# Sign scaling of the second spectral-weight half moved from ScalarE to GpSimd, with the forward width transform and its read-out placed earlier

A Trainium2 kernel in raw Bass, reviewed for correctness before it was run.

## The reference

~~~python
import numpy as np
import jax
import jax.numpy as jnp
def _softmax(x, axis=-1):
    return jax.nn.softmax(x, axis=axis)
def _gelu(x):
    return jax.nn.gelu(x, approximate=True)
def _silu(x):
    return jax.nn.silu(x)
def _sigmoid(x):
    return jax.nn.sigmoid(x)
def _layernorm(x, axis=-1, eps=1e-05):
    m = jnp.mean(x, axis=axis, keepdims=True)
    v = jnp.var(x, axis=axis, keepdims=True)
    return (x - m) / jnp.sqrt(v + eps)
def _scatter_add(tgt, idx, src, axis=0):
    return tgt.at[idx].add(src)
def _segment_sum(src, seg, n):
    return jax.ops.segment_sum(src, seg, n)
kernel_name = 'mk_vit_tower_d1_tok_img256_r4_f01844'
def setup_inputs(seed: int=0):
    np.random.seed(seed)
    _w = jnp.asarray
    def _rec_inputs():
        import jax
        import jax.numpy as jnp
        _rk = jax.random.key(seed)
        x = -0.000596345 + 1.00056 * jax.random.normal(jax.random.fold_in(_rk, 1), (128, 64, 64, 3), jnp.float32)
        return x
    x = _rec_inputs()
    def _L0_tok_setup():
        import jax, jax.numpy as jnp
        import numpy as np
        B, H, W = (16, 64, 64)
        WIDTH, LAYERS, M1, M2 = (32, 4, 12, 12)
        EPS = 1e-05
        def layer_norm(x, g, b):
            mu = jnp.mean(x, axis=-1, keepdims=True)
            var = jnp.mean((x - mu) ** 2, axis=-1, keepdims=True)
            return (x - mu) * jax.lax.rsqrt(var + EPS) * g + b
        def gelu(x):
            return jax.nn.gelu(x, approximate=False)
        def spectral_conv(x, w1, w2):
            b, c, h, w = x.shape
            x_ft = jnp.fft.rfft2(x)
            out_ft = jnp.zeros((b, w1.shape[1], h, w // 2 + 1), dtype=x_ft.dtype)
            out_ft = out_ft.at[:, :, :M1, :M2].set(jnp.einsum('bixy,ioxy->boxy', x_ft[:, :, :M1, :M2], w1))
            out_ft = out_ft.at[:, :, -M1:, :M2].set(jnp.einsum('bixy,ioxy->boxy', x_ft[:, :, -M1:, :M2], w2))
            return jnp.fft.irfft2(out_ft, s=(h, w))
        key = jax.random.key(seed)
        ks = jax.random.split(key, 16)
        scale = 1.0 / (WIDTH * WIDTH)
        d = {'x': jax.random.normal(ks[0], (B, H, W, 3), jnp.float32), 'fc0_w': jax.random.normal(ks[1], (3, WIDTH), jnp.float32) * 0.5, 'fc0_b': jnp.zeros((WIDTH,), jnp.float32), 'ln0_g': jnp.ones((WIDTH,), jnp.float32), 'ln0_b': jnp.zeros((WIDTH,), jnp.float32), 'w1r': jax.random.uniform(ks[2], (LAYERS, WIDTH, WIDTH, M1, M2), jnp.float32) * scale, 'w1i': jax.random.uniform(ks[3], (LAYERS, WIDTH, WIDTH, M1, M2), jnp.float32) * scale, 'w2r': jax.random.uniform(ks[4], (LAYERS, WIDTH, WIDTH, M1, M2), jnp.float32) * scale, 'w2i': jax.random.uniform(ks[5], (LAYERS, WIDTH, WIDTH, M1, M2), jnp.float32) * scale, 'conv_w': jax.random.normal(ks[6], (LAYERS, WIDTH, WIDTH), jnp.float32) * (1.0 / np.sqrt(WIDTH)), 'conv_b': jnp.zeros((LAYERS, WIDTH), jnp.float32), 'ln_g': jnp.ones((LAYERS, WIDTH), jnp.float32), 'ln_b': jnp.zeros((LAYERS, WIDTH), jnp.float32), 'fc1_w': jax.random.normal(ks[7], (WIDTH, 128), jnp.float32) * (1.0 / np.sqrt(WIDTH)), 'fc1_b': jnp.zeros((128,), jnp.float32), 'fc2_w': jax.random.normal(ks[8], (128, 64), jnp.float32) * (1.0 / np.sqrt(128)), 'fc2_b': jnp.zeros((64,), jnp.float32), 'fc3_w': jax.random.normal(ks[9], (64, 1), jnp.float32) * (1.0 / np.sqrt(64)), 'fc3_b': jnp.zeros((1,), jnp.float32)}
        return d
    _L0_tok_all = _L0_tok_setup()
    _L0_tok_in = {k: v for k, v in _L0_tok_all.items() if k in ('fc0_w', 'fc0_b', 'ln0_g', 'ln0_b', 'w1r', 'w1i', 'w2r', 'w2i', 'conv_w', 'conv_b', 'ln_g', 'ln_b', 'fc1_w', 'fc1_b', 'fc2_w', 'fc2_b', 'fc3_w', 'fc3_b')}
    del _L0_tok_all
    def _L0_attn_setup():
        import jax, jax.numpy as jnp
        import numpy as np
        EMBED_DIM = 64
        BATCH = 2
        SEQ = 256
        key = jax.random.key(seed)
        ks = jax.random.split(key, 9)
        d = EMBED_DIM
        s = 1.0 / np.sqrt(d)
        return {'x': jax.random.normal(ks[0], (BATCH, SEQ, d), dtype=jnp.float32), 'Wq': jax.random.uniform(ks[1], (d, d), jnp.float32, -s, s), 'bq': jax.random.uniform(ks[2], (d,), jnp.float32, -s, s), 'Wk': jax.random.uniform(ks[3], (d, d), jnp.float32, -s, s), 'bk': jax.random.uniform(ks[4], (d,), jnp.float32, -s, s), 'Wv': jax.random.uniform(ks[5], (d, d), jnp.float32, -s, s), 'bv': jax.random.uniform(ks[6], (d,), jnp.float32, -s, s), 'Wo': jax.random.uniform(ks[7], (d, d), jnp.float32, -s, s), 'bo': jax.random.uniform(ks[8], (d,), jnp.float32, -s, s)}
    _L0_attn_all = _L0_attn_setup()
    _L0_attn_in = {k: v for k, v in _L0_attn_all.items() if k in ('Wq', 'bq', 'Wk', 'bk', 'Wv', 'bv', 'Wo', 'bo')}
    del _L0_attn_all
    def _L0_ffn_setup():
        import jax, jax.numpy as jnp
        import numpy as np
        E = 8
        K = 2
        D = 64
        H = 128
        DOUT = 64
        EPS = 1e-05
        key = jax.random.key(seed)
        ks = jax.random.split(key, 9)
        s = 0.02
        return {'x': jax.random.normal(ks[0], (4, 2048, D), jnp.float32), 'gamma': 1.0 + 0.05 * jax.random.normal(ks[1], (D,), jnp.float32), 'beta': 0.05 * jax.random.normal(ks[2], (D,), jnp.float32), 'Wr': 0.01 * jax.random.normal(ks[3], (D, E), jnp.float32), 'br': jnp.zeros((E,), jnp.float32), 'W1': s * jax.random.normal(ks[4], (E, D, H), jnp.float32), 'b1': s * jax.random.normal(ks[5], (E, H), jnp.float32), 'W2': s * jax.random.normal(ks[6], (E, H, DOUT), jnp.float32), 'b2': s * jax.random.normal(ks[7], (E, DOUT), jnp.float32)}
    _L0_ffn_all = _L0_ffn_setup()
    _L0_ffn_in = {k: v for k, v in _L0_ffn_all.items() if k in ('gamma', 'beta', 'Wr', 'br', 'W1', 'b1', 'W2', 'b2')}
    del _L0_ffn_all
    return {'x': x, 'L0_tok_fc0_w': _L0_tok_in['fc0_w'], 'L0_tok_fc0_b': _L0_tok_in['fc0_b'], 'L0_tok_ln0_g': _L0_tok_in['ln0_g'], 'L0_tok_ln0_b': _L0_tok_in['ln0_b'], 'L0_tok_w1r': _L0_tok_in['w1r'], 'L0_tok_w1i': _L0_tok_in['w1i'], 'L0_tok_w2r': _L0_tok_in['w2r'], 'L0_tok_w2i': _L0_tok_in['w2i'], 'L0_tok_conv_w': _L0_tok_in['conv_w'], 'L0_tok_conv_b': _L0_tok_in['conv_b'], 'L0_tok_ln_g': _L0_tok_in['ln_g'], 'L0_tok_ln_b': _L0_tok_in['ln_b'], 'L0_tok_fc1_w': _L0_tok_in['fc1_w'], 'L0_tok_fc1_b': _L0_tok_in['fc1_b'], 'L0_tok_fc2_w': _L0_tok_in['fc2_w'], 'L0_tok_fc2_b': _L0_tok_in['fc2_b'], 'L0_tok_fc3_w': _L0_tok_in['fc3_w'], 'L0_tok_fc3_b': _L0_tok_in['fc3_b'], 'L0_attn_Wq': _L0_attn_in['Wq'], 'L0_attn_bq': _L0_attn_in['bq'], 'L0_attn_Wk': _L0_attn_in['Wk'], 'L0_attn_bk': _L0_attn_in['bk'], 'L0_attn_Wv': _L0_attn_in['Wv'], 'L0_attn_bv': _L0_attn_in['bv'], 'L0_attn_Wo': _L0_attn_in['Wo'], 'L0_attn_bo': _L0_attn_in['bo'], 'L0_ffn_gamma': _L0_ffn_in['gamma'], 'L0_ffn_beta': _L0_ffn_in['beta'], 'L0_ffn_Wr': _L0_ffn_in['Wr'], 'L0_ffn_br': _L0_ffn_in['br'], 'L0_ffn_W1': _L0_ffn_in['W1'], 'L0_ffn_b1': _L0_ffn_in['b1'], 'L0_ffn_W2': _L0_ffn_in['W2'], 'L0_ffn_b2': _L0_ffn_in['b2']}
def reference(x, L0_tok_fc0_w, L0_tok_fc0_b, L0_tok_ln0_g, L0_tok_ln0_b, L0_tok_w1r, L0_tok_w1i, L0_tok_w2r, L0_tok_w2i, L0_tok_conv_w, L0_tok_conv_b, L0_tok_ln_g, L0_tok_ln_b, L0_tok_fc1_w, L0_tok_fc1_b, L0_tok_fc2_w, L0_tok_fc2_b, L0_tok_fc3_w, L0_tok_fc3_b, L0_attn_Wq, L0_attn_bq, L0_attn_Wk, L0_attn_bk, L0_attn_Wv, L0_attn_bv, L0_attn_Wo, L0_attn_bo, L0_ffn_gamma, L0_ffn_beta, L0_ffn_Wr, L0_ffn_br, L0_ffn_W1, L0_ffn_b1, L0_ffn_W2, L0_ffn_b2):
    import jax
    import jax.numpy as jnp
    def _L0_tok_ref(x, fc0_w, fc0_b, ln0_g, ln0_b, w1r, w1i, w2r, w2i, conv_w, conv_b, ln_g, ln_b, fc1_w, fc1_b, fc2_w, fc2_b, fc3_w, fc3_b):
        import jax, jax.numpy as jnp
        import numpy as np
        B, H, W = (16, 64, 64)
        WIDTH, LAYERS, M1, M2 = (32, 4, 12, 12)
        EPS = 1e-05
        def layer_norm(x, g, b):
            mu = jnp.mean(x, axis=-1, keepdims=True)
            var = jnp.mean((x - mu) ** 2, axis=-1, keepdims=True)
            return (x - mu) * jax.lax.rsqrt(var + EPS) * g + b
        def gelu(x):
            return jax.nn.gelu(x, approximate=False)
        def spectral_conv(x, w1, w2):
            b, c, h, w = x.shape
            x_ft = jnp.fft.rfft2(x)
            out_ft = jnp.zeros((b, w1.shape[1], h, w // 2 + 1), dtype=x_ft.dtype)
            out_ft = out_ft.at[:, :, :M1, :M2].set(jnp.einsum('bixy,ioxy->boxy', x_ft[:, :, :M1, :M2], w1))
            out_ft = out_ft.at[:, :, -M1:, :M2].set(jnp.einsum('bixy,ioxy->boxy', x_ft[:, :, -M1:, :M2], w2))
            return jnp.fft.irfft2(out_ft, s=(h, w))
        h = layer_norm(x @ fc0_w + fc0_b, ln0_g, ln0_b)
        h = jnp.transpose(h, (0, 3, 1, 2))
        for i in range(LAYERS):
            w1 = w1r[i] + 1j * w1i[i]
            w2 = w2r[i] + 1j * w2i[i]
            x1 = spectral_conv(h, w1, w2)
            x2 = jnp.einsum('bchw,oc->bohw', h, conv_w[i]) + conv_b[i][None, :, None, None]
            h = x1 + x2
            h = jnp.transpose(h, (0, 2, 3, 1))
            h = layer_norm(h, ln_g[i], ln_b[i])
            if i < LAYERS - 1:
                h = gelu(h)
            h = jnp.transpose(h, (0, 3, 1, 2))
        h = jnp.transpose(h, (0, 2, 3, 1))
        h = gelu(h @ fc1_w + fc1_b)
        h = gelu(h @ fc2_w + fc2_b)
        h = h @ fc3_w + fc3_b
        return h[..., 0]
    def _L0_attn_ref(x, Wq, bq, Wk, bk, Wv, bv, Wo, bo):
        import jax, jax.numpy as jnp
        import numpy as np
        EMBED_DIM = 64
        BATCH = 2
        SEQ = 256
        d = x.shape[-1]
        Q = x @ Wq.T + bq
        K = x @ Wk.T + bk
        V = x @ Wv.T + bv
        diff = Q[:, :, None, :] - K[:, None, :, :]
        dist = jnp.sqrt(jnp.sum(diff * diff, axis=-1))
        attn = jax.nn.softmax(-dist / jnp.sqrt(jnp.float32(d)), axis=-1)
        attended = jnp.einsum('bqk,bkd->bqd', attn, V)
        return attended @ Wo.T + bo
    def _L0_ffn_ref(x, gamma, beta, Wr, br, W1, b1, W2, b2):
        import jax, jax.numpy as jnp
        import numpy as np
        E = 8
        K = 2
        D = 64
        H = 128
        DOUT = 64
        EPS = 1e-05
        mu = jnp.mean(x, axis=-1, keepdims=True)
        var = jnp.mean(jnp.square(x - mu), axis=-1, keepdims=True)
        xn = (x - mu) * jax.lax.rsqrt(var + EPS) * gamma + beta
        logits = jnp.einsum('bsd,de->bse', xn, Wr) + br
        top_vals, top_idx = jax.lax.top_k(logits, K)
        w = jax.nn.softmax(top_vals, axis=-1)
        w_full = jnp.einsum('bsk,bske->bse', w, jax.nn.one_hot(top_idx, E, dtype=w.dtype))
        y = jnp.zeros(x.shape[:-1] + (DOUT,), x.dtype)
        for e in range(E):
            h = jax.nn.gelu(jnp.einsum('bsd,dh->bsh', xn, W1[e]) + b1[e], approximate=False)
            y_e = jnp.einsum('bsh,hd->bsd', h, W2[e]) + b2[e]
            y = y + y_e * w_full[..., e, None]
        return y
    h = _L0_tok_ref(x, L0_tok_fc0_w, L0_tok_fc0_b, L0_tok_ln0_g, L0_tok_ln0_b, L0_tok_w1r, L0_tok_w1i, L0_tok_w2r, L0_tok_w2i, L0_tok_conv_w, L0_tok_conv_b, L0_tok_ln_g, L0_tok_ln_b, L0_tok_fc1_w, L0_tok_fc1_b, L0_tok_fc2_w, L0_tok_fc2_b, L0_tok_fc3_w, L0_tok_fc3_b)
    h = h + _L0_attn_ref(_layernorm(h, axis=-1), L0_attn_Wq, L0_attn_bq, L0_attn_Wk, L0_attn_bk, L0_attn_Wv, L0_attn_bv, L0_attn_Wo, L0_attn_bo)
    h = h + _L0_ffn_ref(_layernorm(h, axis=-1), L0_ffn_gamma, L0_ffn_beta, L0_ffn_Wr, L0_ffn_br, L0_ffn_W1, L0_ffn_b1, L0_ffn_W2, L0_ffn_b2)
    return h
_drawn_inputs = setup_inputs
def setup_inputs(seed=0):
    import zlib
    import numpy as np
    out = dict(_drawn_inputs(seed))
    spreads = {'L0_tok_fc0_b': (0.0, 0.1),
     'L0_tok_ln0_g': (1.0, 0.2),
     'L0_tok_ln0_b': (0.0, 0.1),
     'L0_tok_conv_b': (0.0, 0.1),
     'L0_tok_ln_g': (1.0, 0.2),
     'L0_tok_ln_b': (0.0, 0.1),
     'L0_tok_fc1_b': (0.0, 0.1),
     'L0_tok_fc2_b': (0.0, 0.1),
     'L0_ffn_br': (0.0, 0.1)}
    factors = {'L0_tok_w1r': 8.0,
     'L0_tok_w1i': 22.735,
     'L0_tok_w2r': 25.283,
     'L0_tok_w2i': 24.374,
     'L0_attn_Wq': 8.0,
     'L0_attn_bq': 22.969,
     'L0_attn_Wk': 7.484,
     'L0_attn_bk': 24.677,
     'L0_ffn_gamma': 8.0,
     'L0_ffn_beta': 8.0,
     'L0_ffn_b1': 8.0}
    for name, (base, spread) in spreads.items():
        noise = np.random.default_rng([zlib.crc32(name.encode()), seed]).standard_normal(out[name].shape)
        drawn = base * np.exp(spread * noise) if base else spread * noise
        out[name] = jnp.asarray(drawn.astype(out[name].dtype))
    for name, factor in factors.items():
        out[name] = (out[name] * factor).astype(out[name].dtype)
    return out
~~~

## The kernel before

This version passed the check below.

Parts that the change does not touch are left out, as marked.

~~~python
import concourse.bass as bass
from concourse import mybir
from contextlib import ExitStack
B, HH, WW, CH, LAYERS, M = 128, 64, 64, 32, 4, 12
QUADS = B // 4
KX = M + 1
MODES = KX * M
COMP = 4
EPS = 1e-5
F1, F2 = 128, 64
OCH = 4
ROUNDS = 2 * (CH // OCH)
PARTS = ((0, 4), (4, 3), (7, 3), (10, 3))
LOW_K = 7
RUN = KX * CH
NEWTON = 9
D, E, H = 64, 8, 128
PAIRS = 8
STEPS = B // 2 // PAIRS
STORED = ("stem", "layer")
MIXED = ("layer", "head")
def vit_tower(nc, x, p, cst, out, scratch):
    f32, i32, f32r = mybir.dt.float32, mybir.dt.int32, mybir.dt.float32r
    ALU, ACT, AX = mybir.AluOpType, mybir.ActivationFunctionType, mybir.AxisListType
    xmodes, ymodes, hstore, tok, fc0_rows = scratch
    ctx = ExitStack()
    with ctx:
        def sb(name, shape, dt=f32):
            return ctx.enter_context(nc.sbuf_tensor(name, shape, dt))
        def sem(name):
            return ctx.enter_context(nc.semaphore(name))
# ... lines 32 to 52 left out
        with nc.sbuf_tensor("mix_room", [128, 5120], f32) as mix_room:
# ... lines 54 to 78 left out
        c_inh = sb("c_inh", [128, 64])
        c_sign = sb("c_sign", [128, 8])
        conv_bd = sb("conv_bd", [128, LAYERS, 128])
        conv_now = sb("conv_now", [128, 128])
# ... lines 83 to 86 left out
        g_now = sb("g_now", [128, 2])
        fc1_w = sb("fc1_w", [128, F1])
        fc1_b = sb("fc1_b", [128, 1])
        fc2_w = sb("fc2_w", [128, F2])
        fc2_b = sb("fc2_b", [128, 1])
        fc3_w = sb("fc3_w", [128, 32])
        fc3_b = sb("fc3_b", [128, 1])
        def bank(name, shape=[128, 512]):
            return ctx.enter_context(nc.psum_tensor(name, shape, f32))
        ps_y, ps_t1, ps_t2 = bank("ps_y", [128, 2, 512]), bank("ps_t1"), bank("ps_t2")
        ps_s, ps_f = bank("ps_s", [128, 2, 512]), bank("ps_f", [128, 2, 512])
        ps = [ps_y[:, 0, :], ps_y[:, 1, :], ps_t1[:, :], ps_t2[:, :]]
        s = {n: sem(n) for n in (
            "const_in", "const_zero", "fc0_center", "fc0_copied", "fc0_stored", "fc0_placed", "conv_center", "conv_placed",
            "pads_zero", "fc1_shift", "x_loaded", "x_ready", "x_turned", "x_copied", "conv_ready", "g_ready", "bias_ready",
            "h_loaded0", "h_loaded1", "h_stored0", "h_stored1", "y_loaded", "xmodes_stored", "ymodes_stored",
            "y_done", "sq_done", "y_read", "ss_done", "norm_step", "xhat_done", "t1_done", "act_done", "t2_done",
            "px_done", "f_done", "tw_done", "fw_done", "fw_read", "xout_done", "iw_done", "iw_read",
            "x_low", "x_high", "first_low", "first_high", "mix_done", "mix_sum", "mix_read", "w_raw", "w_zero", "w_scaled", "w_added",
            "xt_done", "fc1_done", "g1_done", "fc2_done", "g2_done", "fc3_done", "tok_done", "tok_stored0", "tok_stored1")}
        h_loaded = [s["h_loaded0"], s["h_loaded1"]]
        h_stored = [s["h_stored0"], s["h_stored1"]]
        tok_stored = [s["tok_stored0"], s["tok_stored1"]]
        x_half = [s["x_low"], s["x_high"]]
        x_first = [s["first_low"], s["first_high"]]
        primed = []
        def wait(eng, name, value):
            if isinstance(value, int) and value <= 0:
                return
            which = s[name] if isinstance(name, str) else name
            eng.wait_ge(which, value + sum(start for other, start in primed if other is which))
        def then(eng, name, value):
            wait(eng, name, value)
            if not isinstance(value, int):
                eng.nop(nofuse=True)
        def modes_wanted(half, seq, chunk, ph):
            return KX * (seq - 1) + (LOW_K if half == 0 else KX), 16 * (QUADS * ph + 8 * chunk + 8)
        def modes_part(half, chunk, c):
# ... lines 125 to 129 left out
            return [(dst.rearrange("p (s i) m -> p i s m", i=2)[:, image],
                     src[c].rearrange("p (s i) m -> p i s m", i=2)[:, 1 - image, :, m0:m1]) for image in range(2)]
        def weight_views(slot, cols):
            dst = wslot[:, M:MODES, slot, cols].rearrange("p (k m) o -> p o k m", m=M)
            return dst, w2_raw[:, :, :].rearrange("p o (k m) -> p o k m", m=M)[:, :, ::-1, :]
        block = ctx.enter_context(nc.Block())
        LAST = QUADS * LAYERS
        def quads(eng, body, unroll=False):
# ... lines 138 to 149 left out
            def begin(ph, old, kind):
                for q in range(2):
                    body(QUADS * ph + q, q, kind, old if q == 0 else kind, old, kind, ph, part=q, chunk=2, seq=4 * ph - 2)
            def second(ph, kind):
                for q in range(2, 8):
                    chunk, part = 2 + q // 4, q % 4
# ... lines 156 to 188 left out
        TOK = PAIRS * 128
# ... lines 190 to 221 left out
        DVE_STEPS = 70
# ... lines 223 to 242 left out
        def attention_sync(sp):
# ... lines 244 to 260 left out
            wait(sp, a["stored"], 32 * STEPS)
        def attention_pool(pool):
            wait(pool, "mix_done", KX * 4 * LAYERS)
            nc.gpsimd.memset(ones, 1.0).then_inc(a["ones"], 1)
        def y_of(odd, both):
            return ps_f if both and odd else ps_y
# ... lines 267 to 381 left out
        def attention_scalar(act):
            af = nc.scalar.activation
            act.wait_ge(a["const"], a_consts[0])
            af(q_b2, q_b, ACT.Copy, scale=-2.0).then_inc(a["qb2"], 1)
            act.wait_ge(a["qb2"], 1)
            def experts(i, t0, t1):
# ... lines 388 to 395 left out
            def keep_sum(i, c):
                wait(act, a["down"], (2 * i + c + 1) * E)
                wait(act, a["yt"], i)
                af(y_t[:, 512 * c:512 * c + 512], ps[3][0:D, :], ACT.Copy).then_inc(a["yc"], 1)
            def attention(it, both):
                if both:
                    experts(it - 1, 0, 3)
                act.wait_ge(a["nrmt"], it + 1)
                af(nrm_t, f_flat[0:D, :], ACT.Copy).then_inc(a["nrmtc"], 1)
                if both:
                    experts(it - 1, 3, 4)
# ... lines 407 to 416 left out
                act.wait_ge(a["dm"], it + 1)
                af(prob, d2, ACT.Exp, scale=-1.0 / D ** 0.5).then_inc(a["p"], 1)
                if both:
                    experts(it - 1, 5, 6)
                act.wait_ge(a["pt"], it + 1)
                af(prob_t, s_flat[0:D, :], ACT.Copy).then_inc(a["ptc"], 1)
                if both:
                    experts(it - 1, 6, 7)
                act.wait_ge(a["at"], it + 1)
                af(att_t, f_flat[0:D, :], ACT.Copy).then_inc(a["atc"], 1)
                if both:
                    experts(it - 1, 7, 2 * E)
                act.wait_ge(a["featt"], it + 1)
                wait(act, a["down"], 2 * E * it)
                af(feat_t[0:D, :], f_flat[0:D, :], ACT.Copy).then_inc(a["feattc"], 1)
                af(feat_t[D:2 * D, :], f_flat[0:D, :], ACT.Copy).then_inc(a["fcopy"], 1)
                act.wait_ge(a["ex"], it + 1)
                af(expw, mask, ACT.Exp).then_inc(a["exc"], 1)
                act.wait_ge(a["wt"], it + 1)
                af(w_t, f_flat[0:E, :], ACT.Copy)
                af(w_hl[0:E, :], f_flat[0:E, :], ACT.Copy).then_inc(a["wtc"], 1)
            run_steps(act, attention, experts)
        def attention_vector(dve, newton):
# ... lines 440 to 446 left out
            def experts(i, t0, t1):
                for t in range(t0, t1):
                    dve.wait_ge(a["g"], i * 2 * E + t + 1)
                    dve.wait_ge(a["bc"], i * 2 * E + t + 1)
                    wait(dve, a["down"], i * 2 * E + t - 1)
                    v_.tensor_tensor(hidw[t % 2], hid[t % 2], ps[2][:, :], ALU.mult).then_inc(a["gw"], 1)
            def low_weights(i):
                dve.wait_ge(a["wtc"], i + 1)
# ... lines 455 to 461 left out
            def attention(it, both):
# ... lines 463 to 467 left out
                def norm(dst, src, t):
# ... lines 469 to 475 left out
                    if both and t is not None:
                        experts(it - 1, t + 1, t + 2)
                    v_.tensor_scalar(a_var, a_var, 1.0 / D, EPS, ALU.mult, ALU.add).then_inc(a["step"], 1)
                    newton(dve, a["step"], it * DVE_STEPS + c[0] + 1, a_rs, a_nt, a_var)
                    c[0] += 12
# ... lines 481 to 500 left out
                link(v_.reciprocal(a_rs, a_var))
                v_.tensor_tensor(groups(pnorm), groups(prob), spread(a_rs), ALU.mult).then_inc(a["pn"], 1)
                if both:
                    experts(it - 1, 5, 9)
# ... lines 505 to 532 left out
                link(v_.reciprocal(a_rs, a_var))
                v_.tensor_tensor(groups(wfull, E), groups(wfull, E), spread(a_rs, E), ALU.mult).then_inc(a["w"], 1)
                wait(dve, a["stored"], 32 * it)
                link(v_.tensor_copy(o_tok, h_res))
# ... lines 537 to 552 left out
        def _(sp):
# ... lines 554 to 616 left out
            def store_tok(n, q, j):
                then(sp, "tok_done", 4 * (n - LAST) + 2 * j + 2)
                for wh in range(2):
                    for pr in range(2):
                        r = 32 * (2 * wh + pr)
                        sp.dma_start(tok[bass.ds(4 * q + 2 * j, 2), 2 * pr:2 * pr + 2, 512 * wh:512 * wh + 512].rearrange("i r n -> r i n"),
                                     t_w[r:r + 2, j, :].rearrange("p (i n) -> p i n", i=2)).then_inc(tok_stored[j], 16)
            def body(n, q, front, back1, back2, nxt, ph, part=None, chunk=None, seq=None, mixed=0, slots=None):
                known = isinstance(q, int)
                q1, q2 = ((q - 1) % QUADS, (q - 2) % QUADS) if known else (q - 1, q - 2)
# ... lines 627 to 653 left out
            attention_sync(sp)
        @block.gpsimd
        def _(pool):
            for which, start in primed:
                pool.sem_inc(which, start)
            for t in (fc3_w[:, :], fc0_bd, conv_bd[:, :, :], y_kt[:, :, :]):
                nc.gpsimd.memset(t, 0.0)
            nc.gpsimd.memset(one_row[:, :], 1.0)
            nc.gpsimd.memset(x_cur, 1.0).then_inc(s["const_zero"], 1)
            pool.wait_ge(s["const_in"], consts[0])
            def load_raw(l, rnd, slots):
                parts = "riir" if slots[0] == 0 else "irri"
                o0, done = rnd * OCH % CH, l * ROUNDS + rnd
                then(pool, "w_added", 2 * done)
                for c, part in enumerate(parts):
                    rows = slice(32 * c, 32 * c + 32)
                    for dst, src in ((w1_raw, p[f"tok_w1{part}"]), (w2_raw, p[f"tok_w2{part}"])):
                        pool.dma_start(dst[rows, :, :].rearrange("p o m -> p (o m)"),
                                       src[bass.ds(l, 1), :, o0:o0 + OCH].rearrange("l i o k m -> (l i) (o k m)")
                                       ).then_inc(s["w_raw"], 16)
                if rnd == 0:
                    then(pool, "mix_done", KX * 4 * l)
                    nc.gpsimd.memset(wslot[:, M * M:MODES, :, :], 0.0).then_inc(s["w_zero"], 1)
            def add_weights(n, l, rnd, slot, second):
                o0, done = rnd * OCH % CH, l * ROUNDS + rnd
                then(pool, "xhat_done", 8 * n + 2 + 2 * second)
                then(pool, "w_scaled", 2 * done + 1 + second)
                view, rev = weight_views(slot, slice(o0, o0 + OCH))
                nc.gpsimd.tensor_tensor(view, view, rev, ALU.add).then_inc(s["w_added"], 1)
            def load_first(ph, half, c):
                mixed, stored = modes_wanted(half, 4 * ph, 0, ph)
                then(pool, "mix_done", mixed)
                then(pool, "xmodes_stored", stored)
                for dst, src in modes_part(half, 0, c):
                    pool.dma_start(dst, src).then_inc(x_first[half], 16)
            def load_part(half, seq, chunk, ph):
                mixed, stored = modes_wanted(half, seq, chunk, ph)
                then(pool, "mix_done", mixed)
                then(pool, "xmodes_stored", stored)
                for c in range(COMP):
                    for dst, src in modes_part(half, chunk, c):
                        pool.dma_start(dst, src).then_inc(x_half[half], 16)
            def store_part(part, seq, chunk):
                k0, kn = PARTS[part]
                then(pool, "mix_read", KX * seq + k0 + kn)
                dst = ymodes[8 * chunk:8 * chunk + 8].rearrange("q p n -> (q p n)").rearrange(
                    "(i g t k o) -> t i g k o", i=32, g=3 * COMP, t=4, k=KX)
                for t in range(4):
                    pool.dma_start(dst[t][:, :, k0:k0 + kn, :].rearrange("i g k o -> i g (k o)"),
                                 y_st[32 * t:32 * t + 32, :, 0:kn, :].rearrange("p g k o -> p g (k o)")
                                 ).then_inc(s["ymodes_stored"], 16)
            def order_x(m):
                wait(pool, "xmodes_stored", 16 * m)
                then(pool, "fw_read", m + 1)
                for sx in range(2):
                    src = fw_sb[:, RUN * sx:RUN * sx + RUN].rearrange("p (k r) -> p k r", r=32)[:, :, 0:2 * M]
                    last = nc.gpsimd.tensor_copy(x_out[:, 2 * sx:2 * sx + 2, :, :], src.rearrange("p k (a m) -> p a k m", a=2))
                last.then_inc(s["xout_done"], 1)
            def body(n, q, front, back1, back2, nxt, ph, part=None, chunk=None, seq=None, mixed=0, slots=None):
                source = ph if chunk in (0, 1) else ph - 1
                if part == 0 and chunk != 0:
# ... lines 715 to 731 left out
        def _(pe):
# ... lines 733 to 792 left out
            def turn_out(unit, kind, k, wh, tok_before):
                wait(pe, "xhat_done", unit + 1)
                wait(pe, "act_done", unit if kind in STORED else 8 * LAST)
                if kind == "head":
                    wait(pe, "xt_done", unit - 8 * LAST)
# ... lines 798 to 808 left out
            def fwd_h(m, j, to, mixed, iw_count, fw_count, y_count):
# ... lines 810 to 821 left out
                last.then_inc(s["f_done"], 1)
            def fwd_w(m, iw_count, g1_count):
                then(pe, "tw_done", 2 * m + 2)
                then(pe, "g1_done", g1_count)
# ... lines 826 to 835 left out
            def mix(part, chunk, seq, ph, k, count, tw_count, to, free):
                k0 = PARTS[part][0]
                if k == 0 and part == 0 and chunk == 0:
                    pe.wait_ge(s["w_added"], 2 * ROUNDS * (ph + 1))
                    pe.wait_ge(s["bias_ready"], ph + 1)
                if k == 0 and part in (0, 2):
# ... lines 842 to 846 left out
                wait(pe, "y_read" if to is ps_y else "g1_done", free)
                wait(pe, "mix_read", KX * seq + k0 + k)
                for b in range(count):
                    kx = k0 + k + b
                    half = 0 if kx < LOW_K else 1
                    for g in range(3):
                        for t in range(4):
# ... lines 854 to 857 left out
                            if mode == 0:
                                mm(to[0:32, b, 0:32], one_row[:, :], bias_now[:, :], start=False, stop=True)
                    last.then_inc(s["mix_done"], 1)
            def fc1(v, wh, iw_count, mixed):
                pe.wait_ge(s["xt_done"], v + 1)
                wait(pe, "g1_done", 2 * v - 1)
                wait(pe, "tw_done", 2 * LAST)
                wait(pe, "iw_read", iw_count)
                wait(pe, "mix_read", mixed)
                for i in range(2):
                    r = slice(32 * i, 32 * i + 32)
# ... lines 869 to 891 left out
            def body(n, q, front, back1, back2, nxt, ph, part=None, chunk=None, seq=None, mixed=0, slots=None):
# ... lines 893 to 895 left out
                for k in range(4):
# ... lines 897 to 928 left out
                    elif front is not None:
# ... lines 930 to 932 left out
                        if k == 0:
                            fwd_h(n - 2, 1, ps_s, 0, 2 * i + 1, 0, 0)
                        if k == 2:
                            fwd_h(n - 1, 0, ps_s, 0, 0, n - 1, 0)
                        if k % 2 == 0:
                            wait(pe, "mix_read", mixed)
                            inv_h(n, k, True)
                        if k == 1:
                            inv_w(n, 1, 0, 2 * n - 2, ps_s)
                        if k == 3 and nxt in MIXED:
                            inv_w(n + 1, 0, 0, 2 * n - 1, ps_s)
                        if visit is not None:
                            mix(*visit, ps_y, 2 * (4 * n + k))
                        conv(k, 0, True)
                    if back1 in STORED:
                        turn_back(turned - 1, k, 1)
                    if kind is not None:
                        turn_out(turned + 1, kind, (k + 1) % 4, 1, 0)
                    if front in MIXED:
                        conv(k, 1, True)
                    if k == 1 and back2 in STORED and both:
                        fwd_w(n - 2, 2 * i + 2, 0)
                    if k == 1 and back2 in STORED and front == "stem":
                        fwd_w(n - 2, 0, 0)
                    if k == 2 and nxt in MIXED and front == "stem":
                        inv_w(n + 1, 0, n - 1, 0, ps_s)
            def head_slot(n, k, pair, turned, front, back2, kind, nxt, mixed, visit):
                i, v, opening = n - QUADS, 2 * pair, isinstance(pair, int) and pair == 0
                if front is None:
                    iw_count = 2 * LAST
                else:
                    iw_count = 2 * i + (1 if k == 0 else 3 if k == 3 and nxt in MIXED else 2)
                iw_later = iw_count + (1 if (k == 0 and front in MIXED) or (k == 2 and nxt in MIXED) else 0)
                fw_head[0] = LAST if back2 not in STORED else (LAST - 1 if k < 1 else LAST)
                if k == 1 and back2 in STORED:
                    fwd_w(n - 2, 2 * i + 2, 4 * pair)
                fc1(v, 0, iw_count, mixed)
                if not opening:
                    fc2(v - 1, 1)
                    turn_out(turned - 1, "head", k, 1, pair - 1)
# ... lines 973 to 1000 left out
        def _(act):
# ... lines 1002 to 1015 left out
            def keep_y(unit, k, wh, of):
                wait(act, "t1_done", unit - 7)
                af(y_sb[2 * k + wh], of[:, wh, :], ACT.Copy).then_inc(s["y_read"], 1)
            def px(unit, k, wh, half):
                act.wait_ge(s["t2_done"], unit + 1)
                wait(act, "f_done", half)
                af(h_px[2 * (k % 2) + wh], ps_t2[:, :], ACT.Copy).then_inc(s["px_done"], 1)
            def gelu(unit, m, k, wh, kind):
                act.wait_ge(s["t1_done"], unit + 1)
                if k % 2 == 0 and wh == 0:
                    wait(act, h_stored[k // 2], 16 * m)
                at = 512 * (2 * (k % 2) + wh)
                af(h_new[k // 2][:, at:at + 512], ps_t1[:, :], ACT.Identity if kind == "stem" else ACT.Gelu,
                   bias=g_now[:, 1:2], scale=g_now[:, 0:1]).then_inc(s["act_done"], 1)
            def g1(v, half):
                act.wait_ge(s["fc1_done"], 2 * v + half + 1)
                wait(act, "fc2_done", 2 * v + half - 1)
                src = (ps_s if half else ps_f)[:, :, :].rearrange("p a n -> p (a n)")
                af(h_new[0][:, 1024 * half:1024 * half + 1024], src, ACT.Gelu, bias=fc1_b[:, :]).then_inc(s["g1_done"], 1)
            def g2(v, pair, wh, pr):
                act.wait_ge(s["fc2_done"], 2 * v + pr + 1)
                wait(act, "fc3_done", pair)
                af(gelu2[2 * wh + pr], ps_t2[:, :], ACT.Gelu, bias=fc2_b[:, :]).then_inc(s["g2_done"], 1)
            def sign_w1(l, rnd, o, slot):
                done = l * ROUNDS + rnd
                wait(act, "w_raw", 128 * done + 128)
                wait(act, "w_zero", l + 1)
                af(wslot[:, 0:M * M, slot, o].rearrange("p m o -> p o m"), w1_raw[:, :, :], ACT.Copy,
                   scale=c_sign[:, slot:slot + 1])
            def sign_w2(l, rnd, slot, second):
                if second:
                    wait(act, "w_added", 2 * (l * ROUNDS + rnd) + 1)
                af(w2_raw[:, :, :], w2_raw[:, :, :], ACT.Copy, scale=c_sign[:, 4 + slot:5 + slot]).then_inc(s["w_scaled"], 1)
            def body(n, q, front, back1, back2, nxt, ph, part=None, chunk=None, seq=None, mixed=0, slots=None):
                starts = isinstance(q, int) and q == 0
                if starts and front in MIXED:
                    act.wait_ge(s["y_done"], 8 * n)
                    af(conv_now[:, :], conv_bd[:, bass.ds(ph - 1, 1), :].rearrange("p l o -> p (l o)"), ACT.Copy
                       ).then_inc(s["conv_ready"], 1)
                if part == 0 and chunk == 0:
                    wait(act, "mix_done", KX * seq)
                    af(bias_now[:, :], bias_row[:, bass.ds(32 * ph, 32)], ACT.Copy, scale=float(HH * WW)).then_inc(s["bias_ready"], 1)
                if slots is not None:
                    o = bass.ds(4 * q - 8 * 4 if slots[0] == 0 else 4 * q - 16 * 4, OCH)
                for k in range(4):
                    unit, turned = 2 * (4 * n + k), 2 * (4 * n + k - 3)
                    kind, m, kt = (front, n, 0) if k == 3 else (back1, n - 1, k + 1)
                    if k == 1 and front == "stem" and nxt == "stem":
                        take_x(n + 1)
                    if k == 3 and starts and front in STORED:
                        wait(act, "act_done", 8 * n)
                        af(g_now[:, :], g_all[:, :, bass.ds(ph, 1)].rearrange("p a l -> p (a l)"), ACT.Copy).then_inc(s["g_ready"], 1)
                        act.wait_ge(s["g_ready"], ph + 1)
                    if back1 == "head":
# ... lines 1070 to 1078 left out
                        g1(v, 1)
                        if front is not None:
                            square(unit, 0, ps_y)
                            keep_y(unit, k, 0, ps_y)
                        g2(v, pair, 0, 0)
                        g1(v + 1, 0)
                        g2(v, pair, 0, 1)
                        g1(v + 1, 1)
                        g2(v + 1, pair, 1, 0)
                        if front is not None:
                            square(unit + 1, 1, ps_y)
                            keep_y(unit + 1, k, 1, ps_y)
                        continue
                    if front in MIXED and back1 in STORED:
                        of = y_of(k % 2, True)
                        px(turned - 2, k, 0, 2 * (n - 1) + k // 2)
                        if kind in STORED:
                            gelu(turned, m, kt, 0, kind)
                        if slots is not None and k == 3:
                            sign_w2(ph, q - 8, slots[1], 1)
                        square(unit, 0, of)
                        px(turned - 1, k, 1, 2 * (n - 1) + k // 2)
                        if kind in STORED:
                            gelu(turned + 1, m, kt, 1, kind)
                        keep_y(unit, k, 0, of)
                        square(unit + 1, 1, of)
                        keep_y(unit + 1, k, 1, of)
                        if slots is not None and k == 1:
                            sign_w1(ph, q - 8, o, slots[0])
                            sign_w2(ph, q - 8, slots[0], 0)
                        if slots is not None and k == 2:
                            sign_w1(ph, q - 8, o, slots[1])
                        continue
                    for wh in range(2):
                        if back1 in STORED:
                            px(turned - 2 + wh, k, wh, 2 * (n - 1) + k // 2)
                        if kind in STORED:
                            gelu(turned + wh, m, kt, wh, kind)
                        if slots is not None and k == 3 and wh == 0 and front in STORED:
                            sign_w2(ph, q - 8, slots[1], 1)
                        if front is not None:
                            square(unit + wh, wh, y_of(k % 2, front in MIXED))
                            keep_y(unit + wh, k, wh, y_of(k % 2, front in MIXED))
                    if slots is not None and k == 1 and front in STORED:
                        sign_w1(ph, q - 8, o, slots[0])
                        sign_w2(ph, q - 8, slots[0], 0)
                    if slots is not None and k == 2 and front in STORED:
                        sign_w1(ph, q - 8, o, slots[1])
            take_x(0)
            quads(act, body)
            g2(8 * QUADS - 1, 4 * QUADS - 1, 1, 1)
            attention_scalar(act)
        @block.vector
        def _(dve):
            v_ = nc.vector
            dve.wait_ge(s["const_in"], consts[0])
            v_.memset(ps_s[:, :, :], 0.0).then_inc(s["pads_zero"], 1)
            dve.wait_ge(s["fc0_center"], 1)
            v_.tensor_copy(fc0_c, ps_t1[0:4, 0:32]).then_inc(s["fc0_copied"], 1)
            dve.wait_ge(s["fc1_shift"], 1)
            v_.tensor_tensor(fc1_b[:, :], fc1_b[:, :], ps_y[:, 0, 0:1], ALU.add)
            v_.tensor_scalar(fc1_w[:, :], fc1_w[:, :], g_all[:, 0, 4:5], None, ALU.mult)
            dve.wait_ge(s["conv_center"], 1)
            dve.wait_ge(s["const_zero"], 1)
# ... lines 1143 to 1169 left out
            def normed(unit, half, k, wh):
# ... lines 1171 to 1173 left out
                v_.tensor_tensor(groups(y_sb[2 * k + wh]), groups(y_sb[2 * k + wh]),
                                 rstd[:, k // 2, at:at + 16].unsqueeze(2).to_broadcast([128, 16, 32]), ALU.mult
                                 ).then_inc(s["xhat_done"], 1)
            def sums(unit, k, wh):
                dve.wait_ge(s["sq_done"], unit + 1)
                at = 16 * (2 * (k % 2) + wh)
                v_.tensor_reduce(ss[:, k // 2, at:at + 16], groups(y_sq[wh]), AX.X, ALU.add).then_inc(s["ss_done"], 1)
            def rsqrt_half(n, j):
                step, at, r, t, v = s["norm_step"], NEWTON * (2 * n + j), rstd[:, j, :], nt[:, :], var[:, :]
                dve.wait_ge(s["ss_done"], 8 * n + 4 * j + 4)
                v_.tensor_scalar(v, ss[:, j, :], 64.0 / 9.0 / CH, 64.0 / 9.0 * EPS, ALU.mult, ALU.add).then_inc(step, 1)
                dve.wait_ge(step, at + 1)
                v_.tensor_scalar(r.bitcast(i32), v.bitcast(i32), -0.5, float(0x5F3759DF), ALU.mult, ALU.add).then_inc(step, 1)
                dve.wait_ge(step, at + 2)
                v_.tensor_tensor(t, r, r, ALU.mult).then_inc(step, 1)
                dve.wait_ge(step, at + 3)
                v_.tensor_tensor(t, t, v, ALU.mult).then_inc(step, 1)
                dve.wait_ge(step, at + 4)
                v_.scalar_tensor_tensor(t, t, -10.0 / 3.0, t, ALU.add, ALU.mult).then_inc(step, 1)
                dve.wait_ge(step, at + 5)
                v_.scalar_tensor_tensor(r, t, 5.0, r, ALU.add, ALU.mult).then_inc(step, 1)
                dve.wait_ge(step, at + 6)
                v_.tensor_tensor(t, r, r, ALU.mult).then_inc(step, 1)
                dve.wait_ge(step, at + 7)
                v_.scalar_tensor_tensor(t, t, -4.5 / 64.0, v, ALU.mult, ALU.mult).then_inc(step, 1)
                dve.wait_ge(step, at + 8)
                v_.scalar_tensor_tensor(r, t, 1.5, r, ALU.add, ALU.mult).then_inc(step, 1)
            def mix(part, seq, k, count, of):
                k0 = PARTS[part][0]
                for b in range(count):
                    at = KX * seq + k0 + k + b
                    dve.wait_ge(s["mix_done"], at + 1)
                    if k + b == 0:
                        wait(dve, "ymodes_stored", 64 * (4 * seq + part))
                    total = mix_sum[:, 12 * b:12 * b + 12]
                    y = groups(of[:, b, 0:3 * COMP * CH])
                    v_.tensor_reduce(total, y, AX.X, ALU.add).then_inc(s["mix_sum"], 1)
                    dve.wait_ge(s["mix_sum"], at + 1)
                    v_.scalar_tensor_tensor(y_st[:, :, k + b, :], total.unsqueeze(2).to_broadcast([128, 3 * COMP, CH]), -1.0 / CH, y, ALU.mult, ALU.add).then_inc(s["mix_read"], 1)
            def take_xt(unit, wh):
                v = unit - 8 * LAST
# ... lines 1215 to 1227 left out
            def body(n, q, front, back1, back2, nxt, ph, part=None, chunk=None, seq=None, mixed=0, slots=None):
                for k in range(4):
# ... lines 1230 to 1240 left out
                    if not both:
                        if k == 0 and back2 in STORED:
                            turn_w(n - 2, 1, ps_f)
                        if k == 2 and back2 in STORED:
                            turn_modes(n - 2)
                        if k == 2 and back1 in STORED:
                            turn_w(n - 1, 0, ps_f)
                        if k == 3 and nxt in MIXED:
# ... lines 1249 to 1252 left out
                        if fresh is not None:
                            normed(2 * (4 * m + kn) + wh, 2 * m + kn // 2, kn, wh)
                        if wh == 0 and both:
                            if k == 0:
                                turn_w(n - 2, 1, ps_s)
                            if k == 1:
                                turn_z(n, 1, ps_s)
                            if k == 2:
                                turn_w(n - 1, 0, ps_s)
                            if k == 3 and nxt in MIXED:
                                turn_z(n + 1, 0, ps_s)
                        if wh == 0 and k == 3 and front == "stem" and nxt == "stem":
                            copy_x(n + 1)
                    if both:
                        if visit is not None:
                            mix(*visit, ps_y)
                    if front is not None:
                        sums(unit, k, 0)
                        sums(unit + 1, k, 1)
                        if k == 1 and both:
                            turn_modes(n - 2)
                    if k % 2 and front is not None:
                        rsqrt_half(n, k // 2)
            def head_slot(n, k, unit, turned, front, back2, kind, nxt, fresh, m, kn, visit):
                pair = 4 * (n - 1 - LAST) + k
                opening = isinstance(pair, int) and pair == 0
                if k == 0 and back2 in STORED:
                    turn_w(n - 2, 1, ps_f)
                if k == 1 and back2 in STORED:
                    turn_modes(n - 2)
                if not opening:
                    take_xt(turned - 1, 1)
                    if fresh is not None or k == 2:
                        late = 2 * (4 * n + k - 3)
                        normed(late + 1, 2 * n - 2 + (k + 1) // 2, (k + 1) % 4, 1)
                if visit is not None:
                    mix(*visit, ps_f)
                if k == 0 and front in MIXED:
                    turn_z(n, 1, ps_f)
                if k == 2 and nxt in MIXED:
# ... lines 1293 to 1299 left out
                if front is not None:
                    sums(unit, k, 0)
                if kind is not None:
                    take_xt(turned, 0)
# ... lines 1304 to 1307 left out
            def newton(eng, step, at, r, t, v):
                eng.wait_ge(step, at)
                v_.tensor_scalar(t.bitcast(i32), v.bitcast(i32), 1, None, ALU.logical_shift_right).then_inc(step, 1)
                eng.wait_ge(step, at + 1)
                v_.tensor_scalar(r.bitcast(i32), t.bitcast(i32), -1, 0x5F3759DF, ALU.mult, ALU.add).then_inc(step, 1)
                for i in range(3):
                    eng.wait_ge(step, at + 2 + 3 * i)
                    v_.tensor_tensor(t, r, r, ALU.mult).then_inc(step, 1)
                    eng.wait_ge(step, at + 3 + 3 * i)
                    v_.scalar_tensor_tensor(t, t, -0.5, v, ALU.mult, ALU.mult).then_inc(step, 1)
                    eng.wait_ge(step, at + 4 + 3 * i)
                    v_.scalar_tensor_tensor(r, t, 1.5, r, ALU.add, ALU.mult).then_inc(step, 1)
            copy_x(0)
            quads(dve, body)
# ... lines 1322 to 1355 left out
_PARAMS = ["tok_fc0_w", "tok_fc0_b", "tok_ln0_g", "tok_ln0_b", "tok_w1r", "tok_w1i", "tok_w2r", "tok_w2i", "tok_conv_w",
# ... lines 1357 to 1359 left out
def kernel(**inputs):
# ... lines 1361 to 1367 left out
    x = nc.dram_tensor("x_dram", arrays["x_dram"].shape, f32, kind="ExternalInput").ap()
    p, cst = {}, {}
    for name in _PARAMS:
        arr = _np.ascontiguousarray(inputs[f"L0_{name}"])
        arrays[f"in_{name}"] = arr
        p[name] = nc.dram_tensor(f"in_{name}", arr.shape, f32, kind="ExternalInput").ap()
    for name, arr in transform_tables().items():
        arrays[f"table_{name}"] = arr
        cst[name] = nc.dram_tensor(f"table_{name}", arr.shape, f32, kind="ExternalInput").ap()
    out = nc.dram_tensor("out_dram", (B, HH, WW), f32, kind="ExternalOutput").ap()
    scratch = [nc.dram_tensor(n, shape, f32, kind="Internal").ap() for n, shape in (
# ... lines 1379 to 1384 left out
~~~

## The change

The change takes the in-place sign multiplication of `w2_raw` off the busy ScalarE stream and puts it on GpSimd, directly before the add that folds the reversed half into `wslot`. ScalarE now signals `w_scaled` from `sign_w1` itself, and a new semaphore `w_signed` orders the GpSimd multiply before the GpSimd add. In the mixed steady state, PE issues `fwd_w` before the second `conv` of step 1. VectorE correspondingly runs `turn_modes` between the two `sums`, so the forward modes leave sooner.

~~~diff
--- before.py
+++ after.py
@@ -101,9 +101,9 @@
             "pads_zero", "fc1_shift", "x_loaded", "x_ready", "x_turned", "x_copied", "conv_ready", "g_ready", "bias_ready",
             "h_loaded0", "h_loaded1", "h_stored0", "h_stored1", "y_loaded", "xmodes_stored", "ymodes_stored",
             "y_done", "sq_done", "y_read", "ss_done", "norm_step", "xhat_done", "t1_done", "act_done", "t2_done",
             "px_done", "f_done", "tw_done", "fw_done", "fw_read", "xout_done", "iw_done", "iw_read",
-            "x_low", "x_high", "first_low", "first_high", "mix_done", "mix_sum", "mix_read", "w_raw", "w_zero", "w_scaled", "w_added",
+            "x_low", "x_high", "first_low", "first_high", "mix_done", "mix_sum", "mix_read", "w_raw", "w_zero", "w_scaled", "w_signed", "w_added",
             "xt_done", "fc1_done", "g1_done", "fc2_done", "g2_done", "fc3_done", "tok_done", "tok_stored0", "tok_stored1")}
         h_loaded = [s["h_loaded0"], s["h_loaded1"]]
         h_stored = [s["h_stored0"], s["h_stored1"]]
         tok_stored = [s["tok_stored0"], s["tok_stored1"]]
@@ -676,8 +676,12 @@
                     nc.gpsimd.memset(wslot[:, M * M:MODES, :, :], 0.0).then_inc(s["w_zero"], 1)
             def add_weights(n, l, rnd, slot, second):
                 o0, done = rnd * OCH % CH, l * ROUNDS + rnd
                 then(pool, "xhat_done", 8 * n + 2 + 2 * second)
+                then(pool, "w_raw", 128 * done + 128)
+                nc.gpsimd.tensor_scalar(w2_raw[:, :, :], w2_raw[:, :, :], c_sign[:, 4 + slot:5 + slot], None, ALU.mult
+                                        ).then_inc(s["w_signed"], 1)
+                then(pool, "w_signed", 2 * done + 1 + second)
                 then(pool, "w_scaled", 2 * done + 1 + second)
                 view, rev = weight_views(slot, slice(o0, o0 + OCH))
                 nc.gpsimd.tensor_tensor(view, view, rev, ALU.add).then_inc(s["w_added"], 1)
             def load_first(ph, half, c):
@@ -947,12 +951,12 @@
                     if back1 in STORED:
                         turn_back(turned - 1, k, 1)
                     if kind is not None:
                         turn_out(turned + 1, kind, (k + 1) % 4, 1, 0)
+                    if k == 1 and back2 in STORED and both:
+                        fwd_w(n - 2, 2 * i + 2, 0)
                     if front in MIXED:
                         conv(k, 1, True)
-                    if k == 1 and back2 in STORED and both:
-                        fwd_w(n - 2, 2 * i + 2, 0)
                     if k == 1 and back2 in STORED and front == "stem":
                         fwd_w(n - 2, 0, 0)
                     if k == 2 and nxt in MIXED and front == "stem":
                         inv_w(n + 1, 0, n - 1, 0, ps_s)
@@ -1040,13 +1044,9 @@
                 done = l * ROUNDS + rnd
                 wait(act, "w_raw", 128 * done + 128)
                 wait(act, "w_zero", l + 1)
                 af(wslot[:, 0:M * M, slot, o].rearrange("p m o -> p o m"), w1_raw[:, :, :], ACT.Copy,
-                   scale=c_sign[:, slot:slot + 1])
-            def sign_w2(l, rnd, slot, second):
-                if second:
-                    wait(act, "w_added", 2 * (l * ROUNDS + rnd) + 1)
-                af(w2_raw[:, :, :], w2_raw[:, :, :], ACT.Copy, scale=c_sign[:, 4 + slot:5 + slot]).then_inc(s["w_scaled"], 1)
+                   scale=c_sign[:, slot:slot + 1]).then_inc(s["w_scaled"], 1)
             def body(n, q, front, back1, back2, nxt, ph, part=None, chunk=None, seq=None, mixed=0, slots=None):
                 starts = isinstance(q, int) and q == 0
                 if starts and front in MIXED:
                     act.wait_ge(s["y_done"], 8 * n)
@@ -1093,10 +1093,8 @@
                         of = y_of(k % 2, True)
                         px(turned - 2, k, 0, 2 * (n - 1) + k // 2)
                         if kind in STORED:
                             gelu(turned, m, kt, 0, kind)
-                        if slots is not None and k == 3:
-                            sign_w2(ph, q - 8, slots[1], 1)
                         square(unit, 0, of)
                         px(turned - 1, k, 1, 2 * (n - 1) + k // 2)
                         if kind in STORED:
                             gelu(turned + 1, m, kt, 1, kind)
@@ -1104,25 +1102,21 @@
                         square(unit + 1, 1, of)
                         keep_y(unit + 1, k, 1, of)
                         if slots is not None and k == 1:
                             sign_w1(ph, q - 8, o, slots[0])
-                            sign_w2(ph, q - 8, slots[0], 0)
                         if slots is not None and k == 2:
                             sign_w1(ph, q - 8, o, slots[1])
                         continue
                     for wh in range(2):
                         if back1 in STORED:
                             px(turned - 2 + wh, k, wh, 2 * (n - 1) + k // 2)
                         if kind in STORED:
                             gelu(turned + wh, m, kt, wh, kind)
-                        if slots is not None and k == 3 and wh == 0 and front in STORED:
-                            sign_w2(ph, q - 8, slots[1], 1)
                         if front is not None:
                             square(unit + wh, wh, y_of(k % 2, front in MIXED))
                             keep_y(unit + wh, k, wh, y_of(k % 2, front in MIXED))
                     if slots is not None and k == 1 and front in STORED:
                         sign_w1(ph, q - 8, o, slots[0])
-                        sign_w2(ph, q - 8, slots[0], 0)
                     if slots is not None and k == 2 and front in STORED:
                         sign_w1(ph, q - 8, o, slots[1])
             take_x(0)
             quads(act, body)
@@ -1267,11 +1261,11 @@
                         if visit is not None:
                             mix(*visit, ps_y)
                     if front is not None:
                         sums(unit, k, 0)
-                        sums(unit + 1, k, 1)
                         if k == 1 and both:
                             turn_modes(n - 2)
+                        sums(unit + 1, k, 1)
                     if k % 2 and front is not None:
                         rsqrt_half(n, k // 2)
             def head_slot(n, k, unit, turned, front, back2, kind, nxt, fresh, m, kn, visit):
                 pair = 4 * (n - 1 - LAST) + k
~~~

## The check

The check is the build for the chip, then a run in the instruction-level simulator with its race detector on. The run must end, and the outputs must be finite and agree with the reference within bounds. The ways it can end:

A. it passes
B. a data race: two accesses to the same memory (SBUF, PSUM or DRAM) that nothing orders, a PSUM bank conflict among them
C. a semaphore race: a wait that different increments can meet, or an increment or clear that is not ordered with a wait and can change what the wait sees
D. deadlock or hang: instructions wait on each other for ever, whether the build finds the cycle, the simulator stops, or the run times out
E. NaN or inf turns up in an output or on the way
F. wrong values: finite, but they differ from the reference by more than the check allows
G. a read of memory that was never written or still holds another tile's data, or an access out of bounds
H. the build refuses the kernel: no space, an operand or instruction that the hardware rules do not allow, or a check of the builder such as low-precision accumulation
I. the chip stops the program with an error

## The review, before the run

**`w_scaled` counts.** `sign_w1` runs at k == 1 for `slots[0]` and at k == 2 for `slots[1]`, and each call now increments once. GpSimd waits for `2 * done + 1 + second`, so the first add sees the first slot written and the second add sees both. There are two increments per round, as before, all from ScalarE. Safe.

**`wslot`.** The add reads rows that `sign_w1` wrote, ordered by `w_scaled`. It also reads rows that the memset zeroed, ordered through `wait(act, "w_zero", l + 1)` before `sign_w1`. PE still waits for `w_added` at `2 * ROUNDS * (ph + 1)`. Safe.

**Raw buffers against the next load.** `load_raw` waits for `w_added` at `2 * done`. The second add follows `w_scaled` at `2 * done + 2`, so both `w1_raw` reads are finished. The multiply waits for `w_raw` at `128 * done + 128`, which matches eight DMAs of 16. Safe.

**Multiply to add on GpSimd.** `w_signed` at `2 * done + 1 + second` orders the write of `w2_raw` before the add's read through `rev`. Safe.

**Add to the next multiply on GpSimd.** This place deserves the least trust. Take done = 0:
- Call 0 multiplies `w2_raw` (`w_signed` = 1), then issues the add, which reads `w2_raw` through `rev` and will raise `w_added` to 1.
- Call 1 waits for `xhat_done` at `8 * n + 4` and for `w_raw` at 128, then writes `w2_raw` in place.

Neither wait depends on `w_added`. `xhat_done` comes from `normed` on VectorE, and `w_raw` was already at 128. The wait for `w_signed` at 2 comes after the write.

The old code had exactly the missing edge: `if second: wait(act, "w_added", 2 * (l * ROUNDS + rnd) + 1)`. It was deleted with `sign_w2`. What remains is program order on one engine between a read and an overwrite of the same bytes.

On silicon each Q7 core keeps its own 16 partitions in order, so the values would probably be right. A detector that asks for a semaphore between an instruction's completion and a later conflicting access would object. The kernel itself guards such a pair elsewhere: `wait(act, "act_done", 8 * n)` precedes ScalarE's rewrite of `g_now`, whose earlier readers are ScalarE's own `gelu` calls. That makes an exemption for a same-engine overwrite doubtful, though not excluded.

**PE order at k == 1.** `fwd_w` needs `tw_done` at 2n-2, from `turn_w(n - 2, 1, ps_s)` at VectorE step 0, and `iw_read` at 2i+2, from `turn_z(n, 1, ps_s)` at step 1. The preceding `turn_out(turned + 1, ...)` already needs the `xhat_done` that VectorE raises after that `turn_w`. `conv(1, 1)` targets `ps_f`, while the waits on `fwd_w` point to `ps_s`. No new cycle or bank clash is visible.

**VectorE order.** `turn_modes` waits on PE's `fwd_w`, which no longer stands behind `conv(1, 1)`. `sums(unit + 1)` then waits on that conv through ScalarE. PE needs neither of the two `sums` to reach `fwd_w`. No deadlock.

**ScalarE.** It loses a wait on GpSimd and gains none, so GpSimd is unblocked no later than before.

**Numerics and operands.** The two in-place sign factors are applied in the same order from the same columns, `4 + slot`. `c_sign` is a per-partition pointer covered by the `const_in` wait. All operands of the new multiply appear to be fp32 SBUF, which GpSimd may access. With the list shown, one more semaphore stays within the 256 on the core, of which some are reserved.

Chances: A 36%, B 53%, C 2%, D 3%, E 1%, F 2%, G 1%, H 2%, I 0%.

Forecast: B

## The result

The version failed with a data race.

~~~text
RaceCondition: Single-core race (core 0)
WRITE(w2_raw) without proper synchronization with prior op READ(w2_raw) which is Pool instruction #36, but this WRITE is only synchronized with Pool instructions through #35.
Prior Instruction I-2292 :  PL TensorTensor wait:S[w_scaled]>=1 out=[dt.float32@wslot_set+1536:[[19968, 128], [1, 4], [128, 144]]] in=[dt.float32@wslot_set+1536:[[19968, 128], [1, 4], [128, 144]], dt.float32@w2_raw_set+132:[[576, 128], [144, 4], [-12, 12], [1, 12]]] op=AluOpType.add  update:S[w_added]++1
Current Instruction I-2295 :  PL TensorScalarPtr wait:S[w_raw]>=128 out=[dt.float32@w2_raw_set:[[576, 128], [1, 576]]] in=[dt.float32@w2_raw_set:[[576, 128], [1, 576]], dt.float32@c_sign_set+7:[[8, 128], [1, 1]]] op0=AluOpType.mult reverse0=False op1=AluOpType.bypass reverse1=False apply_transpose=False is_tensor_scalar_addr=False is_scalar_tensor_tensor=False is_tensor_tensor_scan=False negate_second_output=False  update:S[w_signed]++1
~~~

## The repair

A later version passed the same check. Against the failing version:

~~~diff
--- before.py
+++ after.py
@@ -671,19 +671,22 @@
                         pool.dma_start(dst[rows, :, :].rearrange("p o m -> p (o m)"),
                                        src[bass.ds(l, 1), :, o0:o0 + OCH].rearrange("l i o k m -> (l i) (o k m)")
                                        ).then_inc(s["w_raw"], 16)
                 if rnd == 0:
                     then(pool, "mix_done", KX * 4 * l)
                     nc.gpsimd.memset(wslot[:, M * M:MODES, :, :], 0.0).then_inc(s["w_zero"], 1)
             def add_weights(n, l, rnd, slot, second):
                 o0, done = rnd * OCH % CH, l * ROUNDS + rnd
                 then(pool, "xhat_done", 8 * n + 2 + 2 * second)
-                then(pool, "w_raw", 128 * done + 128)
+                if second:
+                    then(pool, "w_added", 2 * done + 1)
+                else:
+                    then(pool, "w_raw", 128 * done + 128)
                 nc.gpsimd.tensor_scalar(w2_raw[:, :, :], w2_raw[:, :, :], c_sign[:, 4 + slot:5 + slot], None, ALU.mult
                                         ).then_inc(s["w_signed"], 1)
                 then(pool, "w_signed", 2 * done + 1 + second)
                 then(pool, "w_scaled", 2 * done + 1 + second)
                 view, rev = weight_views(slot, slice(o0, o0 + OCH))
                 nc.gpsimd.tensor_tensor(view, view, rev, ALU.add).then_inc(s["w_added"], 1)
             def load_first(ph, half, c):
                 mixed, stored = modes_wanted(half, 4 * ph, 0, ph)
                 then(pool, "mix_done", mixed)
~~~

## Why

The fault is in `add_weights`. Each of its two calls per round first rewrites `w2_raw` in place and then adds it, reversed, into `wslot`.

The numbers in the message fit the two calls of the first round:
- The prior instruction, the add, waits for `S[w_scaled]>=1`. That is `2 * done + 1 + second` with done = 0 and second = 0. It reads `w2_raw_set+132` with a step of -12, which is the reversed view (11 × 12 = 132), and it raises `w_added`.
- The current instruction waits for `S[w_raw]>=128`, which is `128 * done + 128` with done = 0. It scales by `c_sign_set+7`, so `4 + slot` is 7 and the slot is 3. The add's output starts at `wslot_set+1536`, which is 12 × 128 and so slot 0 with o0 = 0.

So the add is the first call's and the multiply is the second call's.

Before its multiply, the second call waits for `xhat_done` and for `w_raw`. `xhat_done` is raised on VectorE by `normed`. `w_raw` comes from the load DMAs and had to reach 128 before the first call could proceed. Neither is a consequence of the first add finishing.

The only semaphore that reports the add is `w_added`, and `add_weights` does not wait for it. Pool had waited for `w_signed` at 1, which covers the first multiply. That multiply is presumably #35 and the add #36, which gives "only synchronized with Pool instructions through #35". This reading of the two numbers is inferred from the code order. The second call's wait for `w_signed` at 2 stands after the write and cannot help.

The version before had the edge. ScalarE did the second sign multiply behind `wait(act, "w_added", 2 * (l * ROUNDS + rnd) + 1)`. The move deleted `sign_w2` with that line and brought only the `w_raw` wait to GpSimd.

The repair is one branch. With `second` set, `then(pool, "w_added", 2 * done + 1)` precedes the multiply, so the write is issued only after the first add of that round has completed. This cures the missing order and is not a way of silencing the check. It cannot block for ever, since the add that raises the count stands earlier in the same Pool stream.

Replacing the `w_raw` wait in the second call is not part of the cure. The first call has already waited for the same value, so the wait was redundant. Keeping both waits should pass as well (not run).

The first call of a round needs no such wait. `load_raw` waits for `w_added` at `2 * done` before it issues the new loads, and the first multiply waits for those loads through `w_raw`.

The repair leaves the other parts of the change alone: `fwd_w` before the second `conv`, `turn_modes` between the two `sums`, and `w_scaled` raised by `sign_w1`. They passed with the repair, so they have nothing to do with the failure. The failing run does not show what values it would have produced, because it stopped at the race.

## On a chip

Probably only the checker objects. The Trainium skill's "GPSIMD Engine Reference" says each Q7 core serves its own 16 partitions and starts the next instruction once its share of the last is done, and both operations cover the same 128 partitions, so each core would finish its reads before overwriting them. That page's measured hazard concerns partitions written by a different core, and no chip run of this overwrite is shown.

## The review in hindsight

The forecast was right, and so was the place. The deciding step was to write out the two calls for done = 0 and ask which wait of the second call depends on the first add: "Neither wait depends on `w_added`." The message shows the same pair, with the wait for `w_raw` at 128 that the review names and the wait for `w_scaled` at 1 that its formula gives for done = 0.

The open question was whether the detector excuses a read followed by an overwrite on one engine. The review leaned on the kernel's own habit, `wait(act, "act_done", 8 * n)` before ScalarE rewrites `g_now`. That was sound support, though not proof, and the 36% left on a pass reflects it. The deleted `w_added` line alone could not settle it, since there it ordered ScalarE against GpSimd.

The remarks that `fwd_w`, `turn_modes` and `w_scaled` were safe are borne out by the later version, which passed with them unchanged.

## What to carry to other kernels

When work moves from one engine to another, list every wait the old code held and find its counterpart in the new place. A cross-engine wait does not become unnecessary because both sides now share ScalarE, VectorE or GpSimd. For a buffer rewritten in place several times per round, look for a wait that covers every earlier reader before each write, not only a wait between each write and its own reader. In this run the race detector reported a later overwrite on the same GpSimd queue because no semaphore showed that the earlier read had completed.
